# A change to a kernel

A Trainium2 kernel in raw Bass. Each change is traced through the code before it is run; then its result is given, and at the end why.

## The inputs

The reference program's inputs, by name, type and shape:

~~~text
x: float32 [6250, 128]
src: int32 [100000]
dst: int32 [100000]
edge_weight: float32 [100000]
L0_gnn_W_pre: float32 [128, 128]
L0_gnn_b_pre: float32 [128]
L0_gnn_W_conv: float32 [3, 128, 128]
L0_gnn_b_conv: float32 [3, 128]
L0_gnn_W_upd: float32 [3, 256, 128]
L0_gnn_b_upd: float32 [3, 128]
L1_gnn_W1: float32 [128, 128]
L1_gnn_b1: float32 [128]
L1_gnn_WA: float32 [128, 128]
L1_gnn_WB: float32 [4, 128]
L1_gnn_W2: float32 [128, 256]
L1_gnn_b2: float32 [128]
L2_gnn_W1: float32 [257, 128]
L2_gnn_b1: float32 [128]
L2_gnn_W2: float32 [128, 128]
L2_gnn_b2: float32 [128]
L2_gnn_U1: float32 [256, 128]
L2_gnn_c1: float32 [128]
L2_gnn_U2: float32 [128, 128]
L2_gnn_c2: float32 [128]
L3_gnn_W_msg: float32 [128, 128]
L3_gnn_b_msg: float32 [128]
L3_gnn_W_att: float32 [256, 1]
L3_gnn_b_att: float32 [1]
L3_gnn_W_ih: float32 [384, 128]
L3_gnn_b_ih: float32 [384]
L3_gnn_W_hh: float32 [384, 128]
L3_gnn_b_hh: float32 [384]
L3_gnn_gamma: float32 [128]
L3_gnn_beta: float32 [128]
~~~

## The kernel

This version passes the check below. Parts that the changes do not touch are left out, as marked.

~~~python
import concourse.bass as bass
from concourse import mybir
from contextlib import ExitStack
D = 128
N = 6250
E = 100000
P = 128
BLOCKS = -(-N // P)
NP_ = BLOCKS * P
TILES = -(-E // P)
GROUP = 4
RING = 16
SLOTS = -(-(TILES + BLOCKS - 1) // RING) * RING
SJ = -(-(SLOTS + GROUP) // P)
SPAD = SJ * P
TPAD = SJ * P
QUADS = SLOTS // GROUP
QPL = RING // GROUP
DEEP = 2
CREDIT = RING + GROUP
LOOPS = SLOTS // RING
CB = 7
CH = CB * P
CHUNKS = BLOCKS // CB
MIX = 4
BY_V = (0, 2)
LAG_O = 3
NORM_V = (1, 3, 5)
PARTS = 3
LAYERS = 3
LN_STEPS = 4 * CHUNKS
W_L1 = D + 2 * MIX
SIDE = 4
ES = 256
ES_TILES = -(-E // ES)
CHUNK = 2048
CUTS = -(-E // CHUNK) - 1
STRIP = 8
KEYS = BLOCKS * STRIP
STRIPS = (NP_ + CUTS) // STRIP + 1
VB = -(-STRIPS * STRIP // P)
SPB = P // STRIP
VB_COLS = [min(SPB, STRIPS - u * SPB) * STRIP for u in range(VB)]
BODY = 8
BSLOTS = -(-(ES_TILES + STRIPS + 1) // BODY) * BODY
BJ = -(-BSLOTS // P)
BPAD = BJ * P
BK = -(-ES_TILES // P)
BANKS = 8
DUMMY = VB * SPB
A_ROWS = DUMMY + BODY
PLAN = BPAD + 1 + 3 * BJ + 2 * BK + KEYS + VB
HOTS = 4
ABUF = 4
PLAN_LATER, PLAN_TILES, PLAN_ROWS, PLAN_REAL, PLAN_KEYS, PLAN_LOW = 5, 6, 12, 13, 20, 21
SLOT_AT, SLOT_STEP, SLOT_TURN, SLOT_OUT = 3, 6, 1, 2
SLOT_DMAS = 11
L1, L2 = 0, 1
PAIRS = VB // 2
TWOS = -(-BLOCKS // 2)
IN_TWO = [min(2, BLOCKS - 2 * h) for h in range(TWOS)]
AT_LEAVE, AT_TURN, AT_SPLIT, AT_FOLD, AT_AGG = 6, 3, (7, 10), (9, 12), (17, 20)
AT_ATT = 15
EPS = 1e-5
FAR = -10000.0
LOW = -3.0e38
MATS_A0 = ["pre", "c0", "c1", "c2", "n0", "n1", "n2", "s0", "s1", "s2"]
MATS_A3 = ["msg", "ir", "iz", "in", "hr", "hz", "hn"]
MATS_B = ["W1", "WA", "o_agg", "o_H", "W1s", "W1d", "W2", "U1h", "U1a", "U2"]
COLS = ["pre", "c0", "c1", "c2", "u0", "u1", "u2", "g_b1", "b2", "c1_", "att", "r", "z", "in", "hn", "r2", "z2", "gamma", "beta", "b1_"]
ROWS = ["pre", "o1", "o2", "msg"]
L1_IN = (("ln1", 0), ("H", 1), ("G", 2), ("t1", 3))
AT_ROWS, AT_SUM, AT_ROOT, AT_SCALE, AT_NORM = (CB + k for k in (3, 4, 5, 6, 7))
# ... lines 74 to 76 left out
GRU = (("r", 0), ("z", 0), ("in", 0))
def in_steps(stages):
    return [(name, step - lag) for step in range(CHUNKS + max(lag for _, lag in stages)) for name, lag in stages if 0 <= step - lag < CHUNKS]
def one_by_one(*stages):
    return [(name, c) for name in stages for c in range(CHUNKS)]
BY_A = {"ln0", "pre_T", "ln1", "H", "G", "meanT", "ln2", "u", "ln3", "hn", "r", "z"}
UNITS = [("off", 0), ("slot", 0), ("when", 0)] + one_by_one("ln0") + one_by_one("pre_T")
# ... lines 84 to 88 left out
EVAC = ["A" if name in BY_A else "V" for name, _ in UNITS]
UNIT = {unit_: u for u, unit_ in enumerate(UNITS)}
def evacs(u):
    return EVAC[:u + 1].count(EVAC[u])
def gnn(nc, io, out):
    fp32, i32, bf16, fp16 = mybir.dt.float32, mybir.dt.int32, mybir.dt.bfloat16, mybir.dt.float16
    DVE = mybir.EngineType.DVE
    ALU, ACT = mybir.AluOpType, mybir.ActivationFunctionType
    ctx = ExitStack()
    with ctx:
        def sb(name, shape, dt=fp32):
            return ctx.enter_context(nc.sbuf_tensor(name, shape, dt))
        def sem(name):
            return ctx.enter_context(nc.semaphore(name))
        def dram(name, shape, dt=fp32):
            return nc.dram_tensor(name, shape, dt)
# ... lines 105 to 114 left out
        pl = sb("planes", [P, 6, NP_])
        chunk = lambda p, c: pl[:, p, c * CH:(c + 1) * CH]
        block_of = lambda p, b: pl[:, p, b * P:(b + 1) * P]
        rg = sb("rg", [P, 2624])
# ... lines 119 to 152 left out
        A = lambda name: matA[:, MATS_A0.index(name), :]
        A3 = lambda name: matA[:, MATS_A3.index(name), :]
        B = lambda name: matB[:, MATS_B.index(name), :]
        col = lambda name: cols[:, COLS.index(name):COLS.index(name) + 1]
        over_blocks = lambda name, k: brow[:, ROWS.index(name), :].rearrange("p (o d) -> p o d", o=1).broadcast_to([P, k, D])
        ps = ctx.enter_context(nc.psum_tensor("ps", [P, 8, 512], fp32))
        flat = ps[:, :, :].rearrange("p b n -> p (b n)")
# ... lines 160 to 163 left out
        slot_step, slot_values, slot_rows, slot_turned, slot_out = (sem(f"slot_{n}") for n in ("step", "values", "rows", "turned", "out"))
# ... lines 165 to 179 left out
        hots_ready, counted, evacuated = sem("hots_ready"), sem("counted"), sem("evacuated")
        src_ready = sem("src_ready")
# ... lines 182 to 226 left out
        def free_banks(pe, u):
            if u >= 4:
                pe.wait_ge(out_sem[EVAC[u - 4]], evacs(u - 4))
        def normed_at(n, c):
            if n < 2:
                return n * CHUNKS + c + 1
            if n == 2:
                return 2 * CHUNKS + len([k for k in range(c + 1) if k not in NORM_V])
            return 3 * CHUNKS - len(NORM_V) + c + 1
        def await_out(eng, name, c):
            u = UNIT[name, c]
            eng.wait_ge(out_sem[EVAC[u]], evacs(u))
        def await_unit(eng, name, c):
            eng.wait_ge(node_done, UNIT[name, c] + 1)
# ... lines 241 to 264 left out
        SM = lambda i: small[:, i, :]
# ... lines 266 to 269 left out
        spare = pl[:, 1, 5 * SJ * P:]
        lead = BPAD + 1
        at_slot = spare[:, 0:lead]
        slot_no, dummy_no, not_first = (spare[:, lead + n * BJ:lead + (n + 1) * BJ] for n in range(3))
        tile_no, tile_cut = (spare[:, lead + 3 * BJ + n * BK:lead + 3 * BJ + (n + 1) * BK] for n in range(2))
        from_one = spare[:, lead + 3 * BJ + 2 * BK:lead + 3 * BJ + 2 * BK + KEYS]
        v_no = spare[:, lead + 3 * BJ + 2 * BK + KEYS:PLAN]
        later = pl[:, 0, 0:BK * (BPAD + 2) // 2].bitcast(bf16).rearrange("p (k s) -> p k s", k=BK)
        got2 = pl[:, 0, 0:BJ * 2 * ES].bitcast(i32).rearrange("p (j c e) -> p j c e", j=BJ, c=2)
        big = [pl[:, 1, 0:BJ * ES], rg[:, 0:BJ * ES], pl[:, 5, 0:BJ * ES], pl[:, 5, BJ * ES:2 * BJ * ES]]
        big_f = [b.rearrange("p (j e) -> p j e", j=BJ) for b in big]
        big_i = [b.bitcast(i32).rearrange("p (j e) -> p j e", j=BJ) for b in big]
        under = pl[:, 1, 0:VB * CUTS].rearrange("p (u k) -> p u k", u=VB)
        colT = pl[:, 0, 0:4 * BPAD].rearrange("p (w h s) -> p w h s", w=2, h=2)
        steps = pl[0:1, 5, 0:4 * BPAD].bitcast(i32)
        oh = onehot[:, :, :, :].rearrange("p a g n -> p (a g n)")
        key_row = oh[:, 0:KEYS // 2].bitcast(fp16)
        off_row = oh[:, 256:256 + P].bitcast(bf16)
        no_weights = oh[:, 384:384 + P // 2].bitcast(fp16)
        one_col = oh[:, 448:449].bitcast(bf16)[:, 0:1]
        when = oh[:, 456:456 + 8 * BJ].rearrange("p (n j) -> p n j", j=BJ)
        when_i = oh[:, 540:540 + 8 * BJ].bitcast(i32).rearrange("p (n j) -> p n j", j=BJ)
        plan_i = oh[:, 624:624 + 4 * BJ].bitcast(i32).rearrange("p (j c) -> p j c", c=4)
        tiles_f = oh[:, 672:672 + 3 * BK].rearrange("p (n k) -> p n k", k=BK)
        tiles_i = oh[:, 688:688 + 2 * BK].bitcast(i32).rearrange("p (n k) -> p n k", k=BK)
        key_hot = rg[:, 0:HOTS * KEYS].bitcast(fp16).rearrange("p (b h n) -> p b h n", b=HOTS, h=2)
        src_hot = rg[:, HOTS * KEYS:HOTS * (KEYS + 2 * P)].bitcast(fp16).rearrange("p (b n t) -> p b n t", b=2, t=2 * HOTS)
        count_up = pl[:, 1, 2600:2600 + HOTS * P].bitcast(fp16).rearrange("p (n t) -> p n t", t=2 * HOTS)
        src_val = pl[:, 1, 3200:3200 + BPAD].bitcast(fp16).rearrange("p (h s) -> p h s", h=2)
        strips = scaled[:, :, :].rearrange("p a n -> p (a n)")[:, 0:BODY * KEYS // 2].bitcast(fp16).rearrange("p (b n) -> p b n", b=BODY)
        all_planes = pl[:, :, :].rearrange("p a n -> p (a n)")
        q_rows = [all_planes[:, 3 * NP_ + at:3 * NP_ + at + 3 * NP_ // 2].bitcast(bf16).rearrange("p (b t n) -> p b t n", t=PARTS, n=P) for at in (0, 3 * NP_ // 2)]
        by_block = lambda t: t.rearrange("p (b n) -> p b n", n=P)
        a_blk = [pl[:, b // 2, (b % 2) * (NP_ // 2):(b % 2 + 1) * (NP_ // 2)].bitcast(fp16).rearrange("p (v k) -> p v k", k=BLOCKS)
                 for b in range(ABUF)]
        agg_parts = rg[:, 0:4 * 3 * P // 2].bitcast(bf16).rearrange("p (b k n) -> p b k n", b=4, k=3)
        real_hot = rg[:, 768:768 + 4 * P].bitcast(bf16).rearrange("p (b n) -> p b n", b=4)
        agg_left = rg[:, 1280:1280 + 2 * P].rearrange("p (b n) -> p b n", b=2)
        next_left = rg[:, 1536:1536 + 2 * P].rearrange("p (b n) -> p b n", b=2)
        agg_sum = rg[:, 1792:1792 + 2 * 2 * P].rearrange("p (b k n) -> p b k n", b=2, k=2)
        ps_agg = lambda u: ps[0:VB_COLS[u], u % 2, 0:PARTS * P]
        ps_part = lambda u, t: ps[0:VB_COLS[u], u % 2, t * P:(t + 1) * P]
        ps_new = lambda b: ps[:, 2 + b % 2, 0:P]
        ps_next = lambda b: ps[:, 4 + b % 2, 0:P]
        ps_rows2 = lambda c: flat[:, (2 + c % 2) * 1024:(2 + c % 2) * 1024 + CH]
        def chunk_at(u, step):
            return (u - step) // CB if u >= step and (u - step) % CB == 0 else None
        realT = oh[0:VB, 704:704 + P // 2].bitcast(bf16)
        c_blk = all_planes[:, 4 * NP_:6 * NP_].bitcast(fp16).rearrange("p (b v k) -> p b v k", b=ABUF, k=BLOCKS)
        c_at = lambda u: (u + ABUF // 2) % ABUF
        real_hotT = rg[:, 1536:1536 + 4 * 2 * P].rearrange("p (b j n) -> p b j n", b=4, j=2)
        att_rep = oh[:, 512:512 + 4 * P].rearrange("p (b n) -> p b n", b=4)
        gate = scaled[:, :, :].rearrange("p b (i n k) -> p b i n k", i=2, k=2)
# ... lines 323 to 338 left out
        def used(p, s):
            return s + (CREDIT + p * SLOTS + 1)
        def added(p, s):
            return s + (CREDIT + p * (SLOTS + 1) + 2)
        def selected(p, q):
            return q + (p * (QUADS + 1) - (1 if p > L2 else 0) + 1)
        def steps_at(engine, at, n, top):
            return nc.values_load_multi_w_load_instructions(
                steps[0:1, bass.ds(at, n)], engines=[engine], min_val=0, max_val=top,
                skip_runtime_bounds_check_because="the set-up takes banks modulo their number, and rows from the strips and the dummies")[1]
        def blocks_at(engine, slot):
            return nc.values_load_multi_w_load_instructions(
                blk[0:1, bass.ds(slot, GROUP)], engines=[engine], min_val=0, max_val=NP_ - P,
                skip_runtime_bounds_check_because="the set-up clamps them")[1]
        def stages_of(it, q, lag):
            if isinstance(it, str):
                return q < lag
            return q >= lag if isinstance(it, int) and it == 0 else True
        @block.sync
        def _(sp):
# ... lines 359 to 363 left out
            sp.dma_start(tiles_i[:, 0, :], io["es_ends"]).then_inc(ld_plan, 16)
            sp.dma_start(firsts_i[:, :], io["firsts"].rearrange("(o k) -> o k", o=1).broadcast_to([P, CUTS])).then_inc(ld_plan, 16)
            sp.dma_start(firsts[:, 0, :], io["first_no"].rearrange("(o k) -> o k", o=1).broadcast_to([P, CUTS])).then_inc(ld_plan, 16)
            sp.dma_start(spare[:, 0:PLAN], io["plan"]).then_inc(ld_plan, 16)
            sp.dma_start(rows_view(5), io["x"].rearrange("(b p) d -> p b d", p=P)).then_inc(ld_x, 16)
            sp.dma_start(matA[:, :, :], io["matsA0"]).then_inc(ld_wA, 16)
            sp.dma_start(cols[:, :], io["cols"]).then_inc(ld_misc, 16)
            sp.dma_start(side[:, :, :], io["side"]).then_inc(ld_misc, 16)
            sp.dma_start(brow[:, :, :], io["brow"].rearrange("(o r) d -> o r d", o=1).broadcast_to([P, len(ROWS), D])).then_inc(ld_misc, 16)
            sp.dma_start(pick[:, :, :], io["pick"]).then_inc(ld_misc, 16)
            sp.dma_start(cw[:, 0, :], io["w1c"]).then_inc(ld_misc, 16)
            sp.dma_start(matB[:, :, :], io["matsB"]).then_inc(ld_wB, 16)
            def table(stage, t, plane, w=D):
                both = pl[:, plane:plane + 2, :].rearrange("p a n -> p (a n)")
                for c in range(CHUNKS):
                    await_out(sp, stage, c)
                    sp.dma_start(dram_rows(t)[:, c * CB:(c + 1) * CB, :],
                                 both[:, c * CB * w:(c + 1) * CB * w].rearrange("p (b d) -> p b d", d=w)).then_inc(tab_written, 16)
            def load_rows(it, q):
                sp.wait_ge(run_ready, it * QPL + q + 1)
                s0 = it * RING + q * GROUP
                sp.dma_start(rowbc[:, q], rows_d[:, bass.ds(s0, GROUP), :].rearrange("(o c) g e -> o c (g e)", o=1).broadcast_to([P, 2, GROUP * P])
                             ).then_inc(rows_in[q], 16)
                sp.dma_start(w9[0:9, q, :], w_d[:, bass.ds(s0, GROUP), :].rearrange("k g e -> k (g e)")).then_inc(rows_in[q], 16)
            sp.wait_ge(planned, PLAN_ROWS)
            for at, n, cut in ((0, 2, slice(0, 2)), (2 * BPAD, 1, slice(2, 3)), (3 * BPAD, 1, slice(3, 4))):
                sp.dma_start(plan_d[at:at + n * BPAD].rearrange("(j q c) -> q j c", q=P, c=n), plan_i[:, :, cut],
                             allow_slow_non_contiguous=True).then_inc(st_plan, 16)
            sp.wait_ge(st_plan, 48)
            await_unit(sp, "t_keys", 4)
            sp.dma_start(steps, plan_d[:].rearrange("(o s) -> o s", o=1)).then_inc(ld_row, 16)
            await_out(sp, "t_real", 0)
            sp.dma_start(real_d[:, :], realT).then_inc(st_plan, 16)
            sp.wait_ge(ld_row, 16)
            for s in range(BSLOTS):
                b = s % BODY
                if b == 0:
                    rows = steps_at(mybir.EngineType.SP, 3 * BPAD + s, BODY, A_ROWS - 1)
                sp.wait_ge(evacuated, BANKS + s + 1)
                sp.dma_start(A_d[:, bass.ds(rows[b], 1), :], strips[:, b:b + 1, :]).then_inc(strip_out[b], 16)
            for b in range(BODY):
                sp.wait_ge(strip_out[b], 16 * (BSLOTS // BODY + 1))
            sp.wait_ge(st_plan, 64)
            sp.wait_ge(hots_ready, BSLOTS)
            sp.wait_ge(src_ready, BSLOTS // HOTS)
            for n in range(LAYERS * VB):
                u = n % VB
                k = VB_COLS[u] // STRIP
                if n >= ABUF:
                    sp.wait_ge(agg_done, n - ABUF + 1)
                if n == 2 * VB + ABUF:
                    sp.dma_start(rows_view(5), io["x"].rearrange("(b p) d -> p b d", p=P)).then_inc(ld_x2, 16)
                sp.dma_start(real_row[:, n % ABUF, :], real_d[u:u + 1, :].broadcast_to([P, P])).then_inc(a_in[n % ABUF], 16)
                sp.dma_start(a_blk[n % ABUF][:, 0:VB_COLS[u]].rearrange("p (g r) k -> p g (r k)", r=STRIP), A_d[:, u * SPB:u * SPB + k, :]).then_inc(a_in[n % ABUF], 16)
            sp.wait_ge(slot_out, SJ)
            sp.dma_start(blk_d[:].rearrange("(j q) -> q j", q=P), bsi[:, :], allow_slow_non_contiguous=True).then_inc(st_blk, 16)
            sp.wait_ge(st_blk, 16)
            sp.dma_start(blk[0:1, :], blk_d[:].rearrange("(o s) -> o s", o=1)).then_inc(ld_blk, 16)
            for c in range(CHUNKS):
                sp.wait_ge(elem, c + 1)
                sp.dma_start(dram_rows(x_keep)[:, c * CB:(c + 1) * CB, :], rows_view(2)[:, c * CB:(c + 1) * CB, :]).then_inc(x_moved, 16)
            table("t1", tab1, 3, W_L1)
# ... lines 426 to 441 left out
            for q in range(PAIRS):
                if q == 1:
                    await_unit(sp, "t3", CHUNKS - 1)
                for u in (2 * q, 2 * q + 1):
                    if q >= 2:
                        sp.wait_ge(prep_ready, q - 1)
                    sp.dma_start(real_row[:, u % ABUF, :], real_d[u:u + 1, :].broadcast_to([P, P])).then_inc(real_in[u % ABUF], 16)
                for u in (2 * q, 2 * q + 1):
                    k = VB_COLS[u] // STRIP
# ... lines 451 to 458 left out
        def _(pool):
            def gather(p, table, width):
                pool.wait_ge(tab_written, 16 * CHUNKS * (p + 1))
                for t in range(QUADS):
                    q = t % QPL
                    pool.wait_ge(mm_done, used(p, t * GROUP + GROUP - 1 - RING))
                    for g in range(GROUP):
                        at = t * GROUP + g
                        pool.indirect_dma_start(ring[:, q * GROUP + g, 0:width], None, table[:, :],
                                                bass.IndirectOffsetOnAxis(idxT[:, at:at + 1], 0)).then_inc(gathered[q], 16)
            pool.wait_ge(planned, PLAN_TILES)
            for j in range(BJ):
                pool.indirect_dma_start(got2[:, j, :, :].rearrange("p c e -> p (c e)"), None, io["pairs"],
                                        bass.IndirectOffsetOnAxis(when_i[:, 0, j:j + 1], 0)).then_inc(ld_pairs, 16)
            pool.wait_ge(c_parts, 5)
            pool.dma_start(c_d[:, :].rearrange("(o c) d -> o c d", o=1), cpart[:, :, :]).then_inc(st_c, 16)
# ... lines 475 to 478 left out
            for b in range(BODY):
                pool.wait_ge(strip_out[b], 16 * (BSLOTS // BODY + 1))
            pool.wait_ge(dve_setup, 9)
            for j in range(SJ):
# ... lines 483 to 485 left out
                pool.indirect_dma_start(got.rearrange("p c e -> p (c e)"), None, io["edges"].rearrange("t c e -> t (c e)"),
                                        bass.IndirectOffsetOnAxis(tsi[:, j:j + 1], 0)).then_inc(ld_slots, 16)
                pool.indirect_dma_start(got_w, None, io["weights"],
                                        bass.IndirectOffsetOnAxis(tsi[:, j:j + 1], 0)).then_inc(ld_slots, 16)
                pool.wait_ge(slot_rows, j + 1)
                for c in range(2):
# ... lines 492 to 503 left out
            for t in range(QUADS):
                q = t % (DEEP * QPL)
                pool.wait_ge(mm_done, used(L2, t * GROUP + GROUP - 1 - DEEP * RING))
                for g in range(GROUP):
                    at = t * GROUP + g
                    pool.indirect_dma_start(max_rows[q * GROUP + g], None, tab2[:, :],
                                            bass.IndirectOffsetOnAxis(idxT[:, at:at + 1], 0)).then_inc(max_rows_in[q], 16)
            def prepare(q):
                for u in (2 * q, 2 * q + 1):
# ... lines 513 to 530 left out
        def _(dve):
            chain = [0]
            def link(ins):
                chain[0] += 1
                ins.then_inc(dve_setup, 1)
                dve.wait_ge(dve_setup, chain[0])
            def moments(xp, c):
                for b in range(c * CB, (c + 1) * CB):
                    last = dve.bn_stats(st[:, b, :], rows_view(xp)[:, b, :])
                link(last)
            def statistics(n, xp, c):
                moments(xp, c)
                variances(slice(c * CB, (c + 1) * CB)).then_inc(sqrt_in, 1)
            def variances(k):
                dve.tensor_tensor(stat[:, 0, k], st[:, k, 1], st[:, k, 4], ALU.add)
                dve.tensor_tensor(stat[:, 1, k], st[:, k, 1], st[:, k, 4], ALU.subtract)
                link(dve.tensor_tensor(stat[:, 2, k], st[:, k, 2], st[:, k, 5], ALU.add))
                dve.tensor_tensor(stat[:, 1, k], stat[:, 1, k], stat[:, 1, k], ALU.mult)
                dve.tensor_scalar(stat[:, 2, k], stat[:, 2, k], 1.0 / D, EPS, ALU.mult, ALU.add)
                link(dve.tensor_scalar(stat[:, 0, k], stat[:, 0, k], -0.5, None, ALU.mult))
                return dve.scalar_tensor_tensor(stat[:, 2, k], stat[:, 1, k], 0.25, stat[:, 2, k], ALU.mult, ALU.add)
            def scales(n, c):
                k = slice(c * CB, (c + 1) * CB)
                dve.wait_ge(sqrt_out, CHUNKS * n + c + 1)
                link(dve.reciprocal(stat[:, 4, k], stat[:, 3, k]))
                dve.tensor_tensor(stat[:, 1, k], stat[:, 0, k], stat[:, 4, k], ALU.mult).then_inc(scales_ready, 1)
            def rows_out(stage, c, plane, bias=None):
                await_unit(dve, stage, c)
                src = unit(UNIT[stage, c]).rearrange("p (b d) -> p b d", d=D)
                dst = rows_view(plane)[:, c * CB:(c + 1) * CB, :]
                if bias is None:
                    dve.tensor_copy(dst, src).then_inc(out_V, 1)
                else:
                    dve.tensor_tensor(dst, src, over_blocks(bias, CB), ALU.add).then_inc(out_V, 1)
            def wide_out(stage, c, plane, w, bias):
                both = wide(plane, w)
                await_unit(dve, stage, c)
                src = unit(UNIT[stage, c], CH).rearrange("p (b d) -> p b d", d=D)
                dst = both[:, c * CB:(c + 1) * CB, 0:D]
                if bias is None:
                    dve.tensor_copy(dst, src)
                else:
                    dve.tensor_tensor(dst, src, over_blocks(bias, CB), ALU.add)
                dve.tensor_copy(both[:, c * CB:(c + 1) * CB, D:D + 4],
                                unit(UNIT[stage, c], CH + 4 * CB)[:, CH:].rearrange("p (b d) -> p b d", d=4)).then_inc(out_V, 1)
            def add_chunk(stage, plane, c):
                await_unit(dve, stage, c)
                x = rows_view(plane)[:, c * CB:(c + 1) * CB, :]
                dve.tensor_tensor(x, x, unit(UNIT[stage, c]).rearrange("p (b d) -> p b d", d=D), ALU.add).then_inc(out_V, 1)
            def add_and_count(n, stage, plane, c):
                add_chunk(stage, plane, c)
                dve.wait_ge(out_V, evacs(UNIT[stage, c]))
                statistics(n, plane, c)
            def bias_x(src, dst, bias, c):
                return dve.tensor_tensor(rows_view(dst)[:, c * CB:(c + 1) * CB, :], rows_view(src)[:, c * CB:(c + 1) * CB, :],
                                         over_blocks(bias, CB), ALU.add)
# ... lines 587 to 607 left out
            def slot_link(ins):
                slot_steps[0] += 1
                ins.then_inc(slot_step, 1)
                dve.wait_ge(slot_step, slot_steps[0])
            def slots_in(j):
                SJ_ = lambda i: small[:, i, j:j + 1]
# ... lines 614 to 630 left out
            def slots_out(j):
                dve.wait_ge(slot_turned, j + 1)
                dve.tensor_copy(slots_of(idxT, j), ps_slots(j)[:, 0:P])
                dve.tensor_copy(slots_of(dlT, j), ps_slots(j)[:, P:2 * P])
                dve.tensor_copy(slots_of(dlLT, j), ps_slots(j)[:, 2 * P:3 * P]).then_inc(slot_out, 1)
# ... lines 636 to 640 left out
            def one_hots(dl, t, first_slot, numbers=iota):
                a = numbers.rearrange("p (o n) -> p o n", o=1).broadcast_to([P, GROUP, P])
                b = dl[:, bass.ds(first_slot, GROUP)].rearrange("p (g o) -> p g o", o=1).broadcast_to([P, GROUP, P])
                return dve.tensor_tensor(onehot[:, t % 2], a, b, ALU.is_equal)
            def add_group(p, it, s, bank, ready):
                first = blocks_at(DVE, it * RING + s)
                ready()
                for g in range(GROUP):
                    dve.wait_ge(acc_done, added(p, it * RING + (s + g - 1)))
                    at = pl[:, 0, bass.ds(first[g], P)]
                    dve.tensor_tensor(at, at, ps[:, bank, g * P:(g + 1) * P], ALU.add).then_inc(acc_done, 1)
            planned_so_far = [0]
            def step(ins):
                planned_so_far[0] += 1
                ins.then_inc(planned, 1)
                dve.wait_ge(planned, planned_so_far[0])
            def over_edges(t):
                return t.rearrange("p (j o) -> p j o", o=1).broadcast_to([P, BJ, ES])
# ... lines 659 to 696 left out
            dve.tensor_tensor(plan_i[:, :, 3], when[:, 5, :], dummy_no, ALU.add)
            step(dve.tensor_scalar(vrel[:, :], vrel[:, :], slot_id[:, 0:1], None, ALU.subtract))
            assert planned_so_far[0] == PLAN_ROWS
            step(dve.tensor_scalar(vrel[:, :], vrel[:, :], -1.0, float(P), ALU.mult, ALU.add))
            assert planned_so_far[0] == PLAN_REAL
            dve.wait_ge(ld_x, 16)
# ... lines 703 to 716 left out
            src2, dst2 = got2[:, :, 0, :], got2[:, :, 1, :]
            step(dve.tensor_tensor(big_i[0], dst2, over_edges(when[:, 6, :]), ALU.add))
            step(dve.tensor_scalar(big_i[2], big_i[0], 3, None, ALU.arith_shift_right))
            step(dve.tensor_tensor(big_f[1], big_i[2], over_edges(when[:, 2, :]), ALU.is_equal))
            step(dve.tensor_scalar(big_i[2], big_i[0], STRIP - 1, None, ALU.bitwise_and))
            step(dve.tensor_scalar(big_i[3], src2, 7, None, ALU.arith_shift_right))
            step(dve.scalar_tensor_tensor(big_f[0], big_i[2], float(BLOCKS), big_i[3], ALU.mult, ALU.add))
            dve.tensor_scalar(big_i[2], src2, P - 1, None, ALU.bitwise_and)
            step(dve.scalar_tensor_tensor(big_f[0], big_f[0], 1.0, big_f[1], ALU.add, ALU.mult))
            assert planned_so_far[0] == PLAN_KEYS
            step(dve.tensor_scalar(big_f[3], big_i[2], 1.0, None, ALU.add))
            assert planned_so_far[0] == PLAN_LOW
            await_unit(dve, "t_real", 0)
            dve.tensor_copy(realT, unit(UNIT["t_real", 0], P)[0:VB]).then_inc(out_V, 1)
            for k in range(5):
                await_unit(dve, "t_keys", k)
                dve.tensor_copy(colT.rearrange("p w h s -> p (w h s)")[:, k * 1024:(k + 1) * 1024], unit(UNIT["t_keys", k], 1024)).then_inc(out_V, 1)
            dve.wait_ge(out_V, evacs(UNIT["t_keys", 4]))
            await_unit(dve, "fold", 0)
            dve.tensor_copy(matA[:, 1:1 + LAYERS, :], unit(UNIT["fold", 0])[:, 0:LAYERS * D].rearrange("p (l d) -> p l d", d=D))
            dve.tensor_tensor(cbias[:, :], unit(UNIT["fold", 0])[:, LAYERS * D:LAYERS * D + LAYERS],
                              cols[:, COLS.index("u0"):COLS.index("u0") + LAYERS], ALU.add).then_inc(out_V, 1)
            for c in range(CHUNKS + 1):
                if c < CHUNKS:
                    dve.wait_ge(q_top, c + 1)
                    if c >= 2:
                        dve.wait_ge(q_low, c - 1)
                    dve.tensor_tensor(by_block(hb_rest[:, c % 2, :]), by_block(unit(UNIT["q0", c])), q_rows[0][:, c * CB:(c + 1) * CB, 0, :],
                                      ALU.subtract).then_inc(out_V, 1)
                if c >= 1:
                    cut = slice((c - 1) * CB, c * CB)
                    dve.wait_ge(q_mid, c)
                    dve.tensor_tensor(q_rows[0][:, cut, 2, :], by_block(hb_rest[:, (c - 1) % 2, :]), q_rows[0][:, cut, 1, :], ALU.subtract).then_inc(q_low, 1)
            for h in range(2):
                last = dve.tensor_copy(src_val[:, h, :], colT[:, 1, h, :])
            step(last)
            step(dve.tensor_copy(count_up, key_row[:, 0:P].rearrange("p (n o) -> p n o", o=1).broadcast_to([P, P, 2 * HOTS])))
            for s in range(BSLOTS):
                if s % HOTS == 0:
                    dve.wait_ge(counted, BANKS + max(s - HOTS, 0))
                    vals = src_val[:, :, s:s + HOTS].rearrange("p (o h) s -> p o h s", o=1).broadcast_to([P, P, 2, HOTS])
                    dve.tensor_tensor(src_hot[:, s // HOTS % 2].rearrange("p n (h s) -> p n h s", h=2), count_up.rearrange("p n (h s) -> p n h s", h=2),
                                      vals, ALU.is_equal).then_inc(src_ready, 1)
                dve.wait_ge(counted, BANKS + s + 1 - HOTS)
                for h in range(2):
                    last = dve.tensor_scalar(key_hot[:, s % HOTS, h, :], key_row, colT[:, 0, h, s:s + 1], None, ALU.is_equal)
                last.then_inc(hots_ready, 1)
            dve.wait_ge(counted, BANKS + BSLOTS)
            def unloop(n):
                u, b = n % VB, n % ABUF
                w = VB_COLS[u]
                dve.wait_ge(a_in[b], 32 * (n // ABUF + 1))
                for j in range(2):
                    if 0 <= u - 1 + j < BLOCKS:
                        at = a_blk[b][:, 0:w, u - 1 + j]
                        last = dve.scalar_tensor_tensor(at, real_row[:, b, 0:w], slot_id[:, j:j + 1], at, ALU.not_equal, ALU.mult)
                last.then_inc(unlooped, 1)
            for n in range(2):
                unloop(n)
            def next_low(l, b):
                n = l * BLOCKS + b
                to = q_rows[(l + 1) % 2][:, b]
                dve.wait_ge(q_top, CHUNKS + n + 1)
                if n >= 2:
                    dve.wait_ge(q_mid, CHUNKS + n - 1)
                dve.tensor_tensor(next_left[:, b % 2, :], ps_next(b), to[:, 0, :], ALU.subtract).then_inc(next_rest, 1)
                dve.wait_ge(q_mid, CHUNKS + n + 1)
                dve.tensor_tensor(to[:, 2, :], next_left[:, b % 2, :], to[:, 1, :], ALU.subtract).then_inc(q_low, 1)
            def sum_rows(c):
                x = rows_view(5)[:, c * CB:(c + 1) * CB, :]
                if c == 0:
                    dve.wait_ge(ld_x2, 16)
                dve.wait_ge(rows2_done, c + 1)
                dve.tensor_tensor(x, x, by_block(ps_rows2(c)), ALU.add).then_inc(rows2_out, 1)
                dve.wait_ge(rows2_out, c + 1)
                statistics(1, 5, c)
                bias_x(5, 2, "o1", c).then_inc(elem, 1)
            for l in range(LAYERS):
                for u in range(VB + 2):
# ... lines 796 to 802 left out
                    if u < VB:
                        if n >= 4:
                            dve.wait_ge(new_done, l * BLOCKS + max(u - 3, 0))
                        dve.tensor_scalar(real_hot[:, u % 4, :], off_row, vrel[:, u:u + 1], None, ALU.is_equal)
                        if n + 2 < LAYERS * VB:
                            unloop(n + 2)
# ... lines 809 to 844 left out
            def scale_last(it, q, g):
                if g == 0:
                    dve.wait_ge(gathered[q % QPL], (it + q // QPL) * (16 * GROUP) + 16 * GROUP * (L1 * LOOPS + 1))
                    dve.wait_ge(sel_ready, selected(L1, it * QPL + q))
                s = (q % QPL) * GROUP + g
                dve.tensor_scalar(scaled[:, g, (MIX - 1) * P:MIX * P], onehot[:, q % 2, g, :], ring[:, s, D + MIX - 1:D + MIX], None,
                                  ALU.mult).then_inc(scaled_by_v, 1)
# ... lines 852 to 921 left out
            def transposed_one_hots(it, q):
                dve.wait_ge(mm_done, used(L2, it * RING + q * GROUP - 2 * GROUP + GROUP - 1))
                dve.wait_ge(rows_in[q % QPL], (it + (q // QPL)) * 32 + 32)
                dve.tensor_scalar(selT[:, q % 2, :], rowbc[:, q % QPL, 0, :], slot_id[:, 0:1], None, ALU.is_equal).then_inc(st_ready, 1)
            for c in range(CHUNKS):
                if c in NORM_V:
# ... lines 928 to 936 left out
            def max_step(it, q):
                at = LOOPS if isinstance(it, str) else it
                T = at * QPL + q
                if stages_of(it, q, 2):
# ... lines 941 to 943 left out
                    before = LOW if (isinstance(it, int) and q == 2) else run[:, (q - 3) % 2, GROUP * P - 1:GROUP * P]
                    dve.tensor_tensor_scan(run[:, (q - 2) % 2, :], rowbc[:, (q - 2) % QPL, 1, :], ps[:, 2, :], before, ALU.add, ALU.max).then_inc(run_ready, 1)
                if not isinstance(it, str):
                    transposed_one_hots(at, q + 1)
# ... lines 948 to 1028 left out
        def _(act):
            act.wait_ge(ld_misc, 80)
            def out_chunk(stage, c, dst, func, bias=None, rows=P):
                await_unit(act, stage, c)
                if bias is None:
                    act.activation(dst, unit(UNIT[stage, c])[0:rows], func).then_inc(out_A, 1)
                else:
                    act.activation(dst, unit(UNIT[stage, c]), func, bias=col(bias)).then_inc(out_A, 1)
            def root(n, c):
                act.wait_ge(sqrt_in, CHUNKS * n + c + 1)
                act.activation(stat[:, 3, c * CB:(c + 1) * CB], stat[:, 2, c * CB:(c + 1) * CB], ACT.Sqrt).then_inc(sqrt_out, 1)
            def normalise(n, c, xp, yp):
                act.wait_ge(scales_ready, CHUNKS * n + c + 1)
                for b in range(c * CB, (c + 1) * CB):
                    last = act.activation(rows_view(yp)[:, b, :], rows_view(xp)[:, b, :], ACT.Relu,
                                          scale=stat[:, 4, b:b + 1], bias=stat[:, 1, b:b + 1])
                last.then_inc(normed, 1)
# ... lines 1046 to 1062 left out
            for s in range(BSLOTS):
                b = s % BODY
                if b == 0:
                    banks = steps_at(mybir.EngineType.Activation, 2 * BPAD + s, BODY, (BANKS - 1) * 512)
                act.wait_ge(counted, BANKS + s)
                act.wait_ge(strip_out[b], 16 * (s // BODY + 1))
                act.activation(strips[:, b, :], flat[:, bass.ds(banks[b], KEYS)], ACT.Copy).then_inc(evacuated, 1)
            def next_top(l, b):
                n = l * BLOCKS + b
                to = q_rows[(l + 1) % 2][:, b]
                act.wait_ge(next_done, n + 1)
                act.activation(to[:, 0, :], ps_next(b), ACT.Copy).then_inc(q_top, 1)
                act.wait_ge(next_rest, n + 1)
                act.activation(to[:, 1, :], next_left[:, b % 2, :], ACT.Copy).then_inc(q_mid, 1)
            for l in range(LAYERS):
                for u in range(VB + 2):
                    n, w = l * VB + u, VB_COLS[min(u, VB - 1)]
                    if u < VB:
                        act.wait_ge(agg_summed, n + 1)
                        if n >= 4:
                            act.wait_ge(new_done, l * BLOCKS + max(u - 3, 0))
                        act.activation(agg_parts[0:w, u % 4, 0, :], agg_sum[0:w, u % 2, 0, :], ACT.Copy).then_inc(agg_top, 1)
                        act.wait_ge(agg_rest, n + 1)
# ... lines 1086 to 1151 left out
            def max_step(it, q):
                at = LOOPS if isinstance(it, str) else it
                T = at * QPL + q
# ... lines 1155 to 1219 left out
        def _(pe):
# ... lines 1221 to 1232 left out
            def transposes(stage, c, plane, ready):
                u = UNIT[stage, c]
                free_banks(pe, u)
                ready()
                for b in range(CB):
                    last = pe.transpose(unit(u)[:, b * P:(b + 1) * P], block_of(plane, c * CB + b), ident)
                return last
            def transposed(stage, c, plane, ready):
                transposes(stage, c, plane, ready).then_inc(node_done, 1)
            def rows_of(stage, c, terms, ready, extra=None):
                u = UNIT[stage, c]
                free_banks(pe, u)
                ready()
                for b in range(CB):
                    for n, (plane, mat) in enumerate(terms):
                        last = pe.matmul(unit(u)[:, b * P:(b + 1) * P], block_of(plane, c * CB + b), mat,
                                         start=(n == 0), stop=(n == len(terms) - 1))
                if extra:
                    last = four_more(u, c, *extra)
                last.then_inc(node_done, 1)
            def four_more(u, c, plane, mat):
                for b in range(CB):
                    last = pe.matmul(unit(u, 1024)[:, CH + 4 * b:CH + 4 * b + 4], block_of(plane, c * CB + b), mat, start=True, stop=True)
                return last
            def product(stage, c, terms, ready):
                u = UNIT[stage, c]
                free_banks(pe, u)
                ready()
                for a, z in ((0, 512), (512, CH)):
                    for n, (mat, plane) in enumerate(terms):
                        last = pe.matmul(unit(u)[:, a:z], mat, chunk(plane, c)[:, a:z], start=(n == 0), stop=(n == len(terms) - 1))
                last.then_inc(node_done, 1)
            def settled(*stages):
                for stage in stages:
                    await_out(pe, stage, CHUNKS - 1)
            def sum_edges(p):
                with pe.Fori(0, LOOPS) as i:
                    for q in range(QPL):
                        pe.wait_ge(gathered[q], i * (16 * GROUP) + 16 * GROUP * (p * LOOPS + 1))
                        pe.wait_ge(sel_ready, selected(p, i * QPL + q))
                        pe.wait_ge(acc_done, added(p, i * RING + (q - 2) * GROUP + GROUP - 1))
                        for g in range(GROUP):
                            last = pe.matmul(ps[:, q % 2, g * P:(g + 1) * P], ring[:, q * GROUP + g, 0:D], onehot[:, q % 2, g, :], start=True, stop=True)
                        last.then_inc(mm_done, GROUP)
# ... lines 1277 to 1306 left out
                pe.matmul(unit(u)[:, l * D:(l + 1) * D], A(f"c{l}"), A(f"n{l}"), start=True, stop=True)
            for l in range(LAYERS):
                last = pe.matmul(unit(u)[:, LAYERS * D + l:LAYERS * D + l + 1], A(f"n{l}"), col(f"c{l}"), start=True, stop=True)
            last.then_inc(node_done, 1)
            await_out(pe, "fold", 0)
            for c in range(CHUNKS):
                rows_of("q0", c, [(2, A("c0"))], lambda: await_out(pe, "pre_T", c))
            await_out(pe, "q0", CHUNKS - 1)
            pe.matmul(ps[:, 0, 0:KEYS], no_weights, key_row, start=True, stop=True)
            pe.matmul(ps[:, BANKS - 1, 0:KEYS], no_weights, key_row, start=True, stop=True).then_inc(counted, BANKS)
            pe.wait_ge(ld_row, 16)
            for s in range(BSLOTS):
                b = s % (BODY // 2)
                if b == 0:
                    banks = steps_at(mybir.EngineType.PE, 2 * s, BODY, (BANKS - 1) * 512)
                pe.wait_ge(evacuated, s + BANKS - 5)
                pe.matmul(flat[:, bass.ds(banks[2 * b], 1)], no_weights, key_row[:, 0:1], start=True, stop=True, skip_group_check=True)
                pe.wait_ge(src_ready, s // HOTS + 1)
                pe.wait_ge(hots_ready, s + 1)
                for k in range(2):
                    last = pe.matmul(flat[:, bass.ds(banks[2 * b + 1], KEYS)], src_hot[:, s // HOTS % 2, :, k * HOTS + s % HOTS], key_hot[:, s % HOTS, k, :],
                                     start=False, stop=True, skip_group_check=True)
                last.then_inc(counted, 1)
            pe.wait_ge(evacuated, BANKS + BSLOTS)
            def slots_turn(j):
                pe.wait_ge(slot_values, j + 1)
                if j >= 2:
                    pe.wait_ge(slot_out, j - 1)
                for i, values in enumerate((srcf, dlr, dlLr)):
                    last = pe.transpose(ps_slots(j)[:, i * P:(i + 1) * P], values, ident)
                last.then_inc(slot_turned, 1)
            def turn_rows(c):
                pe.wait_ge(new_out, (LAYERS - 1) * BLOCKS + CB * (c + 1))
                if c >= 2:
                    pe.wait_ge(rows2_out, c - 1)
                for k in range(CB):
                    last = pe.transpose(ps_rows2(c)[:, k * P:(k + 1) * P], block_of(2, c * CB + k), ident)
                last.then_inc(rows2_done, 1)
            for l in range(LAYERS):
                pe.wait_ge(q_low, CHUNKS + l * BLOCKS)
                for u in range(VB + 2):
# ... lines 1348 to 1359 left out
                    if 2 <= u < BLOCKS + 2:
                        b = u - 2
                        pe.wait_ge(agg_low, l * VB + b + 2)
                        if l * BLOCKS + b >= 2:
                            pe.wait_ge(new_out, l * BLOCKS + max(b - 1, 0))
                        pe.matmul(ps_new(b), A(f"s{l}"), block_of(2, b), start=True, stop=False)
                        for v, at in ((b, P), (b + 1, 0)):
# ... lines 1367 to 1370 left out
                    if l < LAYERS - 1 and u >= 3:
                        b = u - 3
                        pe.wait_ge(new_out, l * BLOCKS + b + 1)
                        if l * BLOCKS + b >= 2:
                            pe.wait_ge(next_rest, l * BLOCKS + max(b - 1, 0))
                        pe.matmul(ps_next(b), block_of(2, b), A(f"c{l + 1}"), start=True, stop=True).then_inc(next_done, 1)
                    if l == LAYERS - 1 and chunk_at(u, AT_ROWS) is not None:
# ... lines 1378 to 1440 left out
            def max_step(it, q, deep=0, h=0):
                at = LOOPS if isinstance(it, str) else it
                T = at * QPL + q
# ... lines 1444 to 1496 left out
            def att_of(q):
                pe.wait_ge(prep_ready, q + 1)
                if q >= 2:
                    pe.wait_ge(gate_ready, TWOS * (q - 1))
                for k, u in enumerate((2 * q, 2 * q + 1)):
                    js = [j for j in range(2) if 0 <= u - 1 + j < BLOCKS]
                    for j in js:
                        last = pe.matmul(ps_adv(q)[:, k * P:(k + 1) * P], att_rep[:, (u - 1 + j) % 4, :], real_hotT[:, u % 4, j, :],
                                         start=(j == js[0]), stop=(j == js[-1]))
                last.then_inc(adv_done, 1)
            def fold(b):
                pe.wait_ge(split_done, b + 2)
                if b >= 2:
                    pe.wait_ge(agg_out, b - 1)
                for v, at in ((b, P), (b + 1, 0)):
                    for t in range(PARTS):
                        last = pe.matmul(ps_agg3(b), agg_parts[0:VB_COLS[v], v % 4, t, :], real_hot[0:VB_COLS[v], v % 4, at:at + P],
                                         start=(at == P and t == 0), stop=(at == 0 and t == PARTS - 1))
                last.then_inc(folded, 1)
# ... lines 1516 to 1548 left out
def lay_out(inputs):
# ... lines 1550 to 1569 left out
    io["cst"] = np.concatenate([
        np.eye(P), np.tile(a, (P, 1)), (a[:, None] < a[None, :]), np.ones((P, P)),
        a[:, None] + P * np.arange(SJ)[None, :], np.tile(np.arange(SPAD), (P, 1))], axis=1).astype(f)
    s_no = a[:, None] + P * np.arange(BJ)[None, :]
    t_no = a[:, None] + P * np.arange(BK)[None, :]
    io["plan"] = np.concatenate([
        np.tile(np.arange(-1, BPAD), (P, 1)), s_no, DUMMY + s_no % BODY, s_no > 0, t_no, t_no * ES // CHUNK,
        np.tile(np.arange(1, KEYS + 1), (P, 1)), a[:, None] + P * np.arange(VB)[None, :]], axis=1).astype(f)
# ... lines 1578 to 1592 left out
    io["pick"] = np.tile((np.arange(PARTS * MIX)[:, None, None] % MIX == np.arange(MIX)[None, :, None]).astype(f), (1, 1, P))
    io["w1c"] = np.ascontiguousarray(w1[2 * D:])
    return {k: np.ascontiguousarray(v) for k, v in io.items()}
def kernel(**inputs):
# ... lines 1597 to 1602 left out
    for name, a in lay_out(inputs).items():
        arrays[f"in_{name}"] = a
        io[name] = nc.dram_tensor(f"in_{name}", a.shape, _mybir.dt.from_np(a.dtype), kind="ExternalInput").ap()
    out = nc.dram_tensor("out_0", (NP_, D), _mybir.dt.from_np(_np.dtype("float32")), kind="ExternalOutput").ap()
# ... lines 1607 to 1610 left out
~~~

## The check

Each version is built for the chip and then run in the instruction-level simulator with its race detector on. The run must end, and the outputs must be finite and agree with the reference within bounds. A version can fail by a data race, a semaphore race, a deadlock, NaN or inf, wrong values, a read of memory that it has not written, or a refusal by the build. The simulator fills memory that was never written with NaN and refuses most reads of bytes that still belong to an earlier tile. The race detector takes semaphore waits and drains, with what follows from them, as order. Queue order serves between TensorE's matmuls and transposes, except in the row-tile case below; on another engine it does not order a compute instruction's write after an earlier compute instruction's read, whatever the distance. It also counts as data races, when nothing orders them, two engines on one PSUM bank and 32-partition quadrant, reads included; two matmuls from different row tiles of one tiling mode into one bank and quadrant; and two Pool instructions in which different Q7 cores both read or both write the same 16 partitions, the cores being counted from each operand's start partition. A wait on an engine's compute instruction covers its earlier compute instructions. Most reads of SBUF or PSUM bytes last written under another tensor's name are refused, padding included.

## Change 1, to the kernel above

~~~diff
--- before.py
+++ after.py
@@ -292,10 +292,11 @@
         plan_i = oh[:, 624:624 + 4 * BJ].bitcast(i32).rearrange("p (j c) -> p j c", c=4)
         tiles_f = oh[:, 672:672 + 3 * BK].rearrange("p (n k) -> p n k", k=BK)
         tiles_i = oh[:, 688:688 + 2 * BK].bitcast(i32).rearrange("p (n k) -> p n k", k=BK)
-        key_hot = rg[:, 0:HOTS * KEYS].bitcast(fp16).rearrange("p (b h n) -> p b h n", b=HOTS, h=2)
+        KH = HOTS * KEYS
+        key_hot = [t.bitcast(fp16).rearrange("p (n t) -> p n t", t=2 * HOTS) for t in (rg[:, 0:KH], pl[:, 1, KH:2 * KH])]
         src_hot = rg[:, HOTS * KEYS:HOTS * (KEYS + 2 * P)].bitcast(fp16).rearrange("p (b n t) -> p b n t", b=2, t=2 * HOTS)
-        count_up = pl[:, 1, 2600:2600 + HOTS * P].bitcast(fp16).rearrange("p (n t) -> p n t", t=2 * HOTS)
-        src_val = pl[:, 1, 3200:3200 + BPAD].bitcast(fp16).rearrange("p (h s) -> p h s", h=2)
+        count_up = pl[:, 1, 0:KH].bitcast(fp16).rearrange("p (n t) -> p n t", t=2 * HOTS)
+        key_val, src_val = (pl[:, 1, 2 * KH + n * BPAD:2 * KH + (n + 1) * BPAD].bitcast(fp16).rearrange("p (h s) -> p h s", h=2) for n in range(2))
         strips = scaled[:, :, :].rearrange("p a n -> p (a n)")[:, 0:BODY * KEYS // 2].bitcast(fp16).rearrange("p (b n) -> p b n", b=BODY)
         all_planes = pl[:, :, :].rearrange("p a n -> p (a n)")
         q_rows = [all_planes[:, 3 * NP_ + at:3 * NP_ + at + 3 * NP_ // 2].bitcast(bf16).rearrange("p (b t n) -> p b t n", t=PARTS, n=P) for at in (0, 3 * NP_ // 2)]
@@ -404,7 +405,7 @@
             for b in range(BODY):
                 sp.wait_ge(strip_out[b], 16 * (BSLOTS // BODY + 1))
             sp.wait_ge(st_plan, 64)
-            sp.wait_ge(hots_ready, BSLOTS)
+            sp.wait_ge(hots_ready, BSLOTS // HOTS)
             sp.wait_ge(src_ready, BSLOTS // HOTS)
             for n in range(LAYERS * VB):
                 u = n % VB
@@ -748,19 +749,18 @@
                     dve.wait_ge(q_mid, c)
                     dve.tensor_tensor(q_rows[0][:, cut, 2, :], by_block(hb_rest[:, (c - 1) % 2, :]), q_rows[0][:, cut, 1, :], ALU.subtract).then_inc(q_low, 1)
             for h in range(2):
+                dve.tensor_copy(key_val[:, h, :], colT[:, 0, h, :])
                 last = dve.tensor_copy(src_val[:, h, :], colT[:, 1, h, :])
             step(last)
-            step(dve.tensor_copy(count_up, key_row[:, 0:P].rearrange("p (n o) -> p n o", o=1).broadcast_to([P, P, 2 * HOTS])))
-            for s in range(BSLOTS):
-                if s % HOTS == 0:
-                    dve.wait_ge(counted, BANKS + max(s - HOTS, 0))
-                    vals = src_val[:, :, s:s + HOTS].rearrange("p (o h) s -> p o h s", o=1).broadcast_to([P, P, 2, HOTS])
-                    dve.tensor_tensor(src_hot[:, s // HOTS % 2].rearrange("p n (h s) -> p n h s", h=2), count_up.rearrange("p n (h s) -> p n h s", h=2),
-                                      vals, ALU.is_equal).then_inc(src_ready, 1)
-                dve.wait_ge(counted, BANKS + s + 1 - HOTS)
-                for h in range(2):
-                    last = dve.tensor_scalar(key_hot[:, s % HOTS, h, :], key_row, colT[:, 0, h, s:s + 1], None, ALU.is_equal)
-                last.then_inc(hots_ready, 1)
+            step(dve.tensor_copy(count_up, key_row.rearrange("p (n o) -> p n o", o=1).broadcast_to([P, KEYS, 2 * HOTS])))
+            def hots(to, values, s, n):
+                vals = values[:, :, s:s + HOTS].rearrange("p (o h) s -> p o h s", o=1).broadcast_to([P, n, 2, HOTS])
+                return dve.tensor_tensor(to.rearrange("p n (h s) -> p n h s", h=2), count_up[:, 0:n].rearrange("p n (h s) -> p n h s", h=2),
+                                         vals, ALU.is_equal)
+            for s in range(0, BSLOTS, HOTS):
+                dve.wait_ge(counted, BANKS + max(s - HOTS, 0))
+                hots(src_hot[:, s // HOTS % 2], src_val, s, P).then_inc(src_ready, 1)
+                hots(key_hot[s // HOTS % 2], key_val, s, KEYS).then_inc(hots_ready, 1)
             dve.wait_ge(counted, BANKS + BSLOTS)
             def unloop(n):
                 u, b = n % VB, n % ABUF
@@ -1322,9 +1322,9 @@
                 pe.wait_ge(evacuated, s + BANKS - 5)
                 pe.matmul(flat[:, bass.ds(banks[2 * b], 1)], no_weights, key_row[:, 0:1], start=True, stop=True, skip_group_check=True)
                 pe.wait_ge(src_ready, s // HOTS + 1)
-                pe.wait_ge(hots_ready, s + 1)
+                pe.wait_ge(hots_ready, s // HOTS + 1)
                 for k in range(2):
-                    last = pe.matmul(flat[:, bass.ds(banks[2 * b + 1], KEYS)], src_hot[:, s // HOTS % 2, :, k * HOTS + s % HOTS], key_hot[:, s % HOTS, k, :],
+                    last = pe.matmul(flat[:, bass.ds(banks[2 * b + 1], KEYS)], src_hot[:, s // HOTS % 2, :, k * HOTS + s % HOTS], key_hot[s // HOTS % 2][:, :, k * HOTS + s % HOTS],
                                      start=False, stop=True, skip_group_check=True)
                 last.then_inc(counted, 1)
             pe.wait_ge(evacuated, BANKS + BSLOTS)
~~~

### Trace

1. The diff, hunk by hunk.
- Views: `key_hot` was `rg[:, 0:HOTS * KEYS]` and becomes two buffers, one in `rg` and one in `pl[:, 1, KH:2 * KH]`. `count_up` moves to `pl[:, 1, 0:KH]`, `key_val` is new, and `src_val` moves.
- Sync: the `hots_ready` target goes from BSLOTS to BSLOTS // HOTS.
- Vector: there are extra `key_val` copies and a wider `count_up`. One `tensor_tensor` per four slots replaces eight `tensor_scalar`.
- Tensor: the `hots_ready` target becomes `s // HOTS + 1`, and the moving operand is a strided column of `key_hot[s // HOTS % 2]`.

2. Constants. BLOCKS = 49, NP_ = 6272, CUTS = 48, KEYS = 392, STRIPS = 791, VB = 50. ES_TILES = 391, BSLOTS = 1184, BJ = 10, BPAD = 1280, KH = 1568. BSLOTS // HOTS = 296.

3. Shapes and bounds. `rg[:, 0:1568]` as fp16 is 3136 = 392 * 8 elements, as the rearrange needs. `src_hot` is `rg[:, 1568:2592]` within 2624 and does not meet it. In plane 1: `count_up` 0:1568, `key_hot[1]` 1568:3136, `key_val` 3136:4416, `src_val` 4416:5696. The four are disjoint and end below 6272.

4. Old contents of plane 1. Does `count_up` at 0:1568 destroy `big_f[0]` (0:2560) before TensorE has turned it? The vector stream has run `await_unit(dve, "t_keys", k)` for k = 0..4 first, so every transpose of that stage is complete. Closed.

5. `src_val` now overlaps `spare`, which starts at 4480; `at_slot` is 4480:5761. `from_one` is 5799:6191, and the three slot-number tables start at 5761, so only `at_slot` is hit. The plan load that wrote it precedes the plan, and its visible purpose is the plan, which passed PLAN_LOW with a wait after each `step`. Its reading lines are left out; nothing printed reads it later.

6. First reads of the new names. `key_val[:, h, :]` is copied from `colT[:, 0, h, :]`, and colT was settled by `dve.wait_ge(out_V, evacs(UNIT["t_keys", 4]))`. `step(last)` waits on the last of the four copies, which covers the earlier ones. `count_up` has its own `step`. All inputs of `hots` are therefore written and waited for.

7. Values. `key_row` is compared up to 392, and keys are at most 7 * 49 + 48 + 1 = 392, or 0 where masked. fp16 holds these integers exactly. Element (n, h * 4 + s % 4) is 1 where key n equals the key of half h, slot s. The matmul takes column `k * HOTS + s % HOTS`, the same pairing as `src_hot`. The values agree with the old one-hots.

8. Operand legality. The new `tensor_tensor` has the dimensions that the `src_hot` one already had, with n = 392 in place of 128. The matmul's moving operand is [128, 392] fp16 with a step of 8 elements, and its output is 392 fp32, within one bank. Dim 0 alone carries partitions.

9. Reuse of the two buffers. For s = 8, group 2 writes `key_hot[0]`, last read by slots 0..3. The wait is `counted` >= 8 + 4 = 12, and slot 3 brings it to 8 + 4 = 12. For s = 600 the wait is 604, and slot 595 brings 604. For s = 1180 (group 295, buffer 1) the wait is 8 + 1176 = 1184, reached after slot 1175, the last reader of group 293. No overwrite is early.

10. Tensor side. Slot 0 waits `hots_ready` >= 1, slot 3 also 1, slot 4 waits 2, slot 1183 waits 296. The vector engine makes 296 increments. Group g needs `counted` only through group g - 2, so there is no cycle.

11. What takes plane 1 next? `a_blk[b] = pl[:, b // 2, ...]`: blocks 0 and 1 are plane 0, block 2 is plane 1 at 0:3136, block 3 is plane 1 at 3136:6272. The sync queue writes `a_blk[2]` at n = 2. That covers `key_hot[1]` at 1568:3136 entirely. Before the change `key_hot` was in `rg`, which no `a_blk` touches, so TensorE read nothing in these bytes during the loop. Is the last TensorE read of `key_hot[1]` ordered before that load?

12. The last reader is slot 1183: 1183 // 4 = 295, 295 % 2 = 1, so it reads `key_hot[1]`. Its second matmul raises `counted` from 1191 to 1192.

13. Waits of the sync engine ahead of n = 2:
- `sp.wait_ge(evacuated, BANKS + s + 1)` with s = 1183: 1192.
- `strip_out[b]` >= 16 * 149.
- `st_plan` >= 64.
- `hots_ready` >= 296 and `src_ready` >= 296.
- For n = 2 the branch `if n >= ABUF` is not taken, so no `agg_done` wait applies.

None names `counted`, so each has to be followed to TensorE.

14. Through the evacuation: ScalarE at slot s runs `act.wait_ge(counted, BANKS + s)`. At s = 1183 that is 1191, met once slot 1182 is done. ScalarE's evacuation at s frees an earlier bank while TensorE may still be on slot s. So `evacuated` = 1192 proves slots 0..1182 only.

15. Through the strips: the final `strip_out` counts follow those same evacuations, hence again slot 1182 at most. Through the vector engine: increment 296 of `hots_ready` follows a wait for 1184, slot 1175. It proves the one-hots were written, not read. `dve.wait_ge(counted, BANKS + BSLOTS)` comes after that increment and raises nothing the sync engine waits for before n = 2.

16. Could TensorE's own waits give the order in reverse? `pe.wait_ge(evacuated, s + BANKS - 5)` at s = 1183 needs 1186, which makes TensorE follow ScalarE and tells the sync engine nothing. The two DMAs of n = 0 and n = 1 are not waited for before n = 2. The sync lines from the strip loop to the n loop are all printed, so no hidden wait intervenes.

17. The DMA into `a_blk[2]` and slot 1183's read of `key_hot[1]` are thus unordered. In time the DMA probably lands later, since it follows an evacuation and a strip store, so the values may well be right. Between a TensorE read and a sync-queue DMA the race detector counts only waits and drains, with what follows from them, and these same bytes are both written and read.

18. The remaining places. `count_up`, `key_val` and `src_val` are read only by the vector engine, and the final `hots_ready` increment covers those reads before `a_blk[2]` and `a_blk[3]`. `key_hot[0]` in `rg` is reused by `agg_parts`; the aggregation depends on unlooped blocks, and `unloop` comes after the vector wait for `counted` 1192. Both hold.

19. Weighing. The arithmetic, double buffering and counts hold. One fault remains: moving half of `key_hot` into plane 1 exposes TensorE's last slot to the prefetch of the third adjacency block, whose waits reach only slot 1182. It is present on every schedule as missing order. The forecast is a data race.

Verdict before the run: it fails with a data race (chance of passing: 6 in 100).

### Result

The version failed with a data race.

~~~text
RaceCondition: Single-core race (core 0)
WRITE(planes) without proper synchronization with prior op READ(planes) which is PE instruction #3843, but this WRITE is only synchronized with PE instructions through #3841. The current op is SDMA packets on HWDGE queue of SP (qSPDynamicHW) engines 0,1,2,3,4,5,6,7,8,9,10,11,12,13,14,15 (#1210 on engine 0).
Prior Instruction I-62197 :  PE Matmult out=[dt.float32@ps_set:R[PE_tmp_62195][[4096, 128], [1, 392]]] in=[dt.float16@planes_set+15683:[[75264, 128], [8, 392]], dt.float16@rg_set+4163:[[5248, 128], [8, 128]]] start_tensor_calc=False stop_tensor_calc=True tile_size=(128, 128) tile_position=(0, 0) 
Current Instruction I-9715 :  SP DMACopy out=[dt.float16@planes_set+12544:[[75264, 128], [1, 6272]]] in=[dt.float16@A_d_set+12544:[[316736, 128], [1, 6272]]] queue=qSPDynamicHW mode=Copy oob_is_err=True cce_op=AluOpType.bypass single_packet=False ant_dge_precooked=True  update:S[a_in2]+=16
~~~

## Trying a fix

Steps 11 to 17 found this fault. PE #3843 reads `planes` at fp16 element 15683, column 3 of `key_hot[1]`: slot 1183's first product. The SP load into `a_blk[2]`, from 12544, is ordered only through PE #3841. A wait for `counted` at 1192 is missing.

~~~diff
--- before.py
+++ after.py
@@ -407,4 +407,5 @@
             sp.wait_ge(st_plan, 64)
             sp.wait_ge(hots_ready, BSLOTS // HOTS)
+            sp.wait_ge(counted, BANKS + BSLOTS)
             sp.wait_ge(src_ready, BSLOTS // HOTS)
             for n in range(LAYERS * VB):
~~~

The target is 8 + 1184 = 1192, which only slot 1183's second product raises, so both products have finished before any `a_blk` load. TensorE reaches that increment on `evacuated` 1186 and `hots_ready` 296, neither of which needs these loads, so no cycle arises. The vector engine already waits for the same count. No space changes. The remaining risk is a hidden fault around a left-out reader of plane 1, judged small. Chance of passing: 93 in 100.

The patched version passed the check.

The run confirms the added wait and shows no hidden fault; it was not run on a chip. The patch cures the fault. It orders slightly more than it must: the loads of n = 0 and n = 1 go to plane 0, which slot 1183 does not read, yet they now wait as well. A wait under `n == 2` in the load loop would spare them, but no run tested that. The change itself stays whole.

## Why change 1 failed

The check's rule decides: semaphore waits and what follows from them give order. In the passing kernel `key_hot` lay wholly in `rg`, which no `a_blk` covers. The Trainium skill's page "TensorE: Matmul & The Clock Gate" says matmuls complete in program order, so a count raised by the slot's second product covers its first. The Trainium skill's page "Trainium Architecture — The Big Picture" calls unsynced concurrent access to the same memory a real hazard. The strip store probably delays the load past slot 1183's matmuls, but nothing guarantees it; no run on a chip tested whether it does harm there.

The trace in hindsight. The forecast was right, and by the reported cause. Steps 12 to 14 decided it and hold: the evacuation wait stops one slot short. Step 15 holds too, since the last `hots_ready` increment proves a write and not TensorE's reads.

The result bears out step 16's answer to whether TensorE's own waits or the earlier DMAs order the last slot: they do not. Step 5 rested on left-out readers of `at_slot`, and step 18 partly on left-out aggregation lines. The patched version, with one wait added, passed, so the check found no fault in either place. The trace named no second fault.

To carry over. When a scratch buffer moves into memory that a later DMA prefetch overwrites, check that the DMA's waits, with what follows from them, cover the last reader's final instruction. A consumer stage that waits for one count less proves only the work up to that count, here the slot before.
